# A change to a kernel

A Trainium2 kernel in raw Bass. Each change is traced through the code before it is run; then its result is given, and at the end why.

## The inputs

The reference program's inputs, by name, type and shape:

~~~text
x: float32 [3125, 32]
src: int32 [100000]
dst: int32 [100000]
edge_attr_4: float32 [100000, 4]
L0_gnn_W1: float32 [64, 64]
L0_gnn_b1: float32 [64]
L0_gnn_W2: float32 [64, 128]
L0_gnn_b2: float32 [128]
L0_gnn_W3: float32 [128, 64]
L0_gnn_b3: float32 [64]
L0_gnn_W4: float32 [64, 32]
L0_gnn_b4: float32 [32]
L2_gnn_weight: float32 [32, 32]
L2_gnn_bias: float32 [32]
L3_gnn_Wl1: float32 [32, 256]
L3_gnn_Wr1: float32 [32, 256]
L3_gnn_att1: float32 [8, 32]
L3_gnn_b1: float32 [32]
L3_gnn_g1: float32 [32]
L3_gnn_be1: float32 [32]
L3_gnn_Wl2: float32 [32, 256]
L3_gnn_Wr2: float32 [32, 256]
L3_gnn_att2: float32 [8, 32]
L3_gnn_b2: float32 [32]
L3_gnn_g2: float32 [32]
L3_gnn_be2: float32 [32]
L3_gnn_Wl3: float32 [32, 256]
L3_gnn_Wr3: float32 [32, 256]
L3_gnn_att3: float32 [8, 32]
L3_gnn_b3: float32 [32]
L3_gnn_g3: float32 [32]
L3_gnn_be3: float32 [32]
~~~

## The kernel

This version passes the check below. Parts that the changes do not touch are left out, as marked.

~~~python
from contextlib import ExitStack
import numpy as np
import concourse.bass as bass
from concourse import mybir
ALU = mybir.AluOpType
ACT = mybir.ActivationFunctionType
AX = mybir.AxisListType
F32 = mybir.dt.float32
BF16 = mybir.dt.bfloat16
I32 = mybir.dt.int32
F16 = mybir.dt.float16
P = 128
N = 3125
C = 32
E = 100000
W = -(-N // P)
LAST = N - (W - 1) * P
BLOCK = 256
BLOCKS = -(-E // BLOCK)
STEPS = -(-(BLOCKS + W - 1) // 8) * 8
SLOTS = 2 * STEPS
G = SLOTS // 8
HALF = G // 2
ROWS = 4
NO_NODE = 8191
HID = 64
H = 8
HC = H * C
LAYERS = 3
PIECES = 16
PIECE = 4
CHUNK = PIECES * PIECE
CHUNKS = SLOTS // CHUNK
Q = SLOTS // PIECES
LAG = 10
SPAN = 512
FOLD = SPAN // P
GROUPS = -(-W // FOLD)
# ... lines 39 to 44 left out
TAB = C + 3 * C // 2
ZC = HC + H
HK = C + 1
PC = H * HK
# ... lines 49 to 52 left out
def build(nc, x, edge_blocks, L0, W_gcn, b_gcn, gat, out):
    with ExitStack() as ctx:
        def sb(name, shape, dt=F32):
            return ctx.enter_context(nc.sbuf_tensor(name, shape, dt))
        def sem(name):
            return ctx.enter_context(nc.semaphore(name))
# ... lines 59 to 64 stand in the diff
        XQ = sb("XQ", [P, QUADS * P])
        T1 = XQ[:, 0:W * C].rearrange("p (w c) -> p w c", c=C)
        T2 = sb("T2", [P, W, C])
        nodecol = sb("nodecol", [P, 12, W])
        acc = sb("acc", [P, W, 272])
        idx = sb("idx", [P, SLOTS], I32)
        dloc = sb("dloc", [P, SLOTS])
        region0 = sb("region0", [P, SLOTS * H])
# ... lines 73 to 77 left out
        packed = sb("packed", [1, G], I32)
        rows = sb("rows", [P, 3, 8, TAB])
        x0_dram = nc.dram_tensor("x0_dram", [P, W * C], F32).ap()
        hot = sb("hot", [P, 2, 8, P])
        turned = sb("turned", [P, 2, 8 * P], BF16)
# ... lines 83 to 88 stand in the diff
        iota = sb("iota", [P, P])
        ones = sb("ones", [P, P])
        w1 = sb("w1", [P, P])
        w2 = sb("w2", [P, 2, P])
        w3 = sb("w3", [P, HID])
        w4 = sb("w4", [HID, C])
        bcol = sb("bcol", [P, 2])
# ... lines 96 to 112 left out
        ahead = sb("ahead", [1, 2, H, PIECES + 1])
        behind = sb("behind", [1, 2, H, PIECES + 1])
# ... lines 115 to 140 left out
        tabparts = tabf.bitcast(BF16).rearrange("p (w c) -> p w c", w=W)
# ... lines 142 to 146 left out
        step_win = accf[:, 3500:3500 + STEPS + 4]
        step_blk = accf[:, 3930:3930 + STEPS + 4]
        step_tmp = accf[:, 4360:4360 + STEPS + 4]
        o0, o1, o2 = region0[:, :], region1[:, :], region2[:, :]
        spreads = [t.rearrange("p (q r h) -> p q r h", q=Q, r=PIECES) for t in (o0, accf[:, 0:SLOTS * H])]
        blocks_i = o1[:, 0:4 * 1024].bitcast(I32).rearrange("p (g r) -> p g r", g=4)
        blocks_f = o2[:, 0:4 * 1024].rearrange("p (g r) -> p g r", g=4)
# ... lines 154 to 160 left out
        srchot = o1[:, 0:8 * (P + W)].bitcast(BF16).rearrange("p (r j c) -> p r j c", r=2, j=8)
        gone = o2[:, 4 * 1024:4 * 1024 + SLOTS]
        last = o2[:, 4 * 1024 + SLOTS:4 * 1024 + 2 * SLOTS]
        sltmp = xT[:, :, :].rearrange("p a b -> p (a b)")[:, 0:SLOTS]
        nodeT = o2[0:HID, 0:W * P]
# ... lines 166 to 171 stand in the diff
        rows4 = [rows[:, 0, :, :], rows[:, 1, :, :]] + [o0[:, 5120 + 640 * k:5120 + 640 * (k + 1)].rearrange(
            "p (j c) -> p j c", j=8) for k in range(2)]
        parts4 = [r.rearrange("p j c -> p (j c)").bitcast(BF16).rearrange("p (j c) -> p j c", j=8) for r in rows4]
        dhot = [o2[:, 1024 * k:1024 * (k + 1)].rearrange("p (j n) -> p j n", j=8) for k in range(2)]
        picked = [o2[:, 2048 + 1792 * k:2048 + 1792 * (k + 1)].rearrange("p (j g c) -> p j g c", j=8, g=GROUPS)
# ... lines 177 to 179 left out
        h1 = o1[:, 0:512]
        h2 = o1[:, 512:1536]
        h3 = o1[:, 1536:1536 + 8 * (HID + 1)].rearrange("p (j c) -> p j c", j=8)
# ... lines 183 to 188 left out
        hotb = o1[:, 2560:3584].bitcast(BF16).rearrange("p (b j n) -> p b j n", b=2, j=8)
        rowparts = [rows[:, b, :, :].rearrange("p j c -> p (j c)").bitcast(BF16).rearrange("p (j c) -> p j c", j=8)
# ... lines 191 to 200 left out
        YC = accf[:, 0:QUADS * P]
# ... lines 202 to 217 left out
        flags_turned = sem("flags_turned")
        flags_copied = sem("flags_copied")
        table_ready = sem("table_ready")
        table_stored = sem("table_stored")
        idx_made = sem("idx_made")
# ... lines 223 to 229 stand in the diff
        att_spread = sem("att_spread")
        halves_in = [sem(f"halves_in{b}") for b in range(2)]
# ... lines 232 to 235 left out
        d_made, lasts_made, e_made = sem("d_made"), sem("lasts_made"), sem("e_made")
        weight_made, fall_made, fdiag_made = sem("weight_made"), sem("fall_made"), sem("fdiag_made")
# ... lines 238 to 250 stand in the diff
        h3_summed, h3_made = sem("h3_summed"), sem("h3_made")
        agg_summed = sem("agg_summed")
        acc_added = sem("acc_added")
        src_abs, src_hot, grp_hot = sem("src_abs"), sem("src_hot"), sem("grp_hot")
        degree_step, degree_summed = sem("degree_step"), sem("degree_summed")
        r_made, r_stored = sem("r_made"), sem("r_stored")
# ... lines 257 to 261 left out
        rows_in4 = [sem(f"rows_in{q}") for q in range(4)]
# ... lines 263 to 274 left out
        xq_turned, xq_made, squared = sem("xq_turned"), sem("xq_made"), sem("squared")
        scaled, norm_turned, x_given, tab_copied = sem("scaled"), sem("norm_turned"), sem("x_given"), sem("tab_copied")
# ... lines 277 to 301 stand in the diff
        def piece_slots(g):
            c, n = g // 8, piece_of(g)
            return [CHUNK * c + PIECE * n + j for j in range(4)] + [CHUNK * c + CHUNK // 2 + PIECE * n + j for j in range(4)]
        def rows_there(l, g):
            n = l * G + g
            return rows_in3[n % 3], 16 * sum(8 - k % 2 for k in range(n % 3, n + 1, 3))
# ... lines 308 to 315 stand in the diff
        def pool_attention(pool, l):
            pool.wait_ge(table_stored, 16 * (l + 4))
            for g in range(G):
# ... lines 319 to 322 left out
                for j, s in enumerate(piece_slots(g)[0:8 - g % 2]):
                    pool.indirect_dma_start(
                        rows[:, n % 3, j, :], None, table,
                        bass.IndirectOffsetOnAxis(ap=idx[:, s:s + 1], axis=0)).then_inc(rows_in3[n % 3], 16)
        def pool_convolution(pool, pas):
            pool.wait_ge(table_stored, 16 * (pas + 1))
            for p_, g in enumerate(PLAIN):
# ... lines 330 to 332 left out
                for j in range(8):
                    pool.indirect_dma_start(
                        rows4[at % 4][:, j, :], None, table,
                        bass.IndirectOffsetOnAxis(ap=idx[:, 8 * g + j:8 * g + j + 1], axis=0)).then_inc(rows_in4[at % 4], 16)
        @block.gpsimd
        def _(pool):
# ... lines 339 to 345 left out
            pool.iota(lastmask[:, :], [[0, 1]], 0, 1, allow_small_or_imprecise_dtypes=True).then_inc(consts_made, 1)
            pool.iota(lane[:, :], [[0, 1]], 0, 1, allow_small_or_imprecise_dtypes=True).then_inc(consts_made, 1)
            pool.wait_ge(steps_made, 1)
            for g in range(4):
                pool.indirect_dma_start(
                    blocks_i[:, g, :], None, edge_blocks,
                    bass.IndirectOffsetOnAxis(ap=block_no[:, g:g + 1], axis=0)).then_inc(blocks_in, 16)
# ... lines 353 to 358 left out
        def window_of(eng, code, k):
            return nc.s_assert_within(eng.snap((code >> (5 * k)) & 31), 0, W - 1,
                                      skip_runtime_bounds_check_because="DVE clamps the windows that it packs")
        def load_windows(sp, codes, at, b):
            code = sp.value_load(codes[0:1, at], min_val=0, max_val=(1 << 20) - 1)
            for k in range(4):
                w = window_of(sp, code, k)
                sp.dma_start(xwin[:, b, k, :], table[bass.ds(w * P, P), C:TAB].bitcast(BF16)
# ... lines 367 to 386 stand in the diff
                b, c, n = g % 2, g // 8, piece_of(g)
                if l * G + g >= 2:
                    sp.wait_ge(x_made, 4 * (l * G + g - 1))
                load_windows(sp, packed2, slice(g, g + 1), b)
                for half in range(2):
                    at = 512 * (n % 2)
                    sp.dma_start(turned[:, b, 512 * half:512 * (half + 1)],
                                 turned_dram[8 * c + 4 * half + n // 2, :, at:at + 512]).then_inc(halves_in[b], 16)
            def hot_for(k):
# ... lines 396 to 398 left out
                for half in range(2):
                    at = 512 * (n % 2)
                    sp.dma_start(hot[:, b, 4 * half:4 * half + 4, :].rearrange("p j n -> p (j n)"),
                                 hot_dram[8 * c + 4 * half + n // 2, :, at:at + 512]).then_inc(hot_in[b], 16)
            def numbers_for(c):
                if c >= CHUNKS:
                    return
                at = l * CHUNKS + c
                if at >= 2:
                    sp.wait_ge(bt1_made, FOLD * (at - 1))
                first = CHUNK * c + CHUNK // 2 + 4 * PIECE + PIECE - 1
                sp.dma_start(rline1[at % 2].rearrange("p (n e) -> p n e", n=4),
                             r_dram.rearrange("a (f e) -> (a f) e", f=2)[first:first + 13:4, :].partition_broadcast(P)
                             ).then_inc(r1_in[at % 2], 16)
# ... lines 413 to 423 left out
        def sp_convolution(sp, pas):
            sp.wait_ge(table_stored, 16 * (pas + 1))
            for d, g in enumerate(DENSE):
# ... lines 427 to 434 left out
                sp.dma_start(dhot[b].rearrange("p j n -> p (j n)"), hot_dram[g, :, :]).then_inc(dhot_in[b], 16)
# ... lines 436 to 440 left out
        def _(sp):
# ... lines 442 to 446 left out
            sp.dma_start(dst_i[0:BLOCKS - full * P, full * BLOCK:(full + 1) * BLOCK],
                         edge_blocks[full * P:BLOCKS, BLOCK:2 * BLOCK]).then_inc(edges_in, 16)
            sp.dma_start(X[:, 0:W - 1, :], x[0:(W - 1) * P, :].rearrange("(w p) c -> p w c", p=P)).then_inc(x_in, 16)
            sp.dma_start(X[0:LAST, W - 1, :], x[(W - 1) * P:N, :]).then_inc(x_in, 16)
            sp.wait_ge(r_made, 1)
# ... lines 452 to 460 stand in the diff
            sp_convolution(sp, 2)
            for l in range(LAYERS):
                store_table(sp, 3 + l)
                if l == 0:
                    sp.dma_start(x0_dram, X[:, :, :].rearrange("p w c -> p (w c)")).then_inc(x0_stored, 16)
                sp_attention(sp, l)
            sp.wait_ge(x0_stored, 16)
            sp.wait_ge(bt1_made, FOLD * CHUNKS * LAYERS)
            sp.dma_start(T2[:, :, :].rearrange("p w c -> p (w c)"), x0_dram).then_inc(x0_in, 16)
            sp.wait_ge(table_ready, 4 + LAYERS)
            sp.dma_start(out[0:(W - 1) * P, :].rearrange("(w p) c -> p w c", p=P), X[:, 0:W - 1, :]).then_inc(out_stored, 16)
            sp.dma_start(out[(W - 1) * P:N, :], X[0:LAST, W - 1, :]).then_inc(out_stored, 16)
# ... lines 473 to 484 left out
        for l, (Wl, Wr, att, bias, gamma, beta) in enumerate(gat):
# ... lines 486 to 491 left out
            weights += [(attrow[l][:, :], flat.partition_broadcast(P))]
            weights += [(chan[l][q * C:(q + 1) * C, k:k + 1], v.rearrange("(p a) -> p a", a=1))
                        for q in range(4) for k, v in enumerate((bias, gamma, beta))]
            weights += [(brow[l][:, k, :], v.partition_broadcast(P)) for k, v in enumerate((bias, gamma, beta))]
# ... lines 496 to 536 stand in the diff
                n = 8 - g % 2
                act.activation(xs[:, (g // 8) % 2, g % 8, 0:n, 0:C], rows[:, (l * G + g) % 3, 0:n, 0:C], ACT.Copy).then_inc(xs_kept, 1)
            def turn(g):
                act.wait_ge(x_made, 4 * (l * G + g + 1))
                act.activation(xT[:, g % 2, :], ps[:, XT, :], ACT.Copy).then_inc(xt_ready, 1)
            def leaky(g, t):
# ... lines 543 to 545 left out
                for side in range(2):
                    act.activation(rz[g % 2][:, 2 * t + side, :], ps[:, Z + side, :], ACT.Relu).then_inc(rz_made, 1)
            def weights_of(k):
# ... lines 549 to 551 left out
                to = px[k % 2].rearrange("p (a j) c -> p a j c", a=2)
                act.activation(to[:, :, :, PC:PC + H],
                               endmax.rearrange("p (j a r) -> p a j r", j=4, a=2)[:, :, :, H * n:H * n + H],
                               ACT.Copy).then_inc(pm_made, 1)
# ... lines 556 to 606 left out
        def _(act):
# ... lines 608 to 629 left out
            for to, of in ((XQ[:, 0:512], ps[:, 2, :]), (XQ[:, 512:768], ps[:, 3, 0:256]), (XQ[0:C, 768:896], ps[0:C, 3, 256:384])):
                act.activation(to, of, ACT.Copy).then_inc(xq_made, 1)
            for l in range(LAYERS):
# ... lines 633 to 637 left out
                for n in range(YT):
                    c = min(4, 2 * W - 4 * n) * P
                    act.wait_ge(y_turned, l * YT + n + 1)
                    act.activation(yT[:, 512 * n:512 * n + c], ps[:, 1 + n % 6, 0:c], ACT.Copy).then_inc(y_copied, 1)
# ... lines 642 to 646 left out
                if l < LAYERS - 1:
                    act.wait_ge(scaled, 2 * l + 2)
# ... lines 649 to 714 stand in the diff
                d = dbase + i // 4
                b = d % 2
                pe.wait_ge(bt_made, FOLD * (d + 1))
                if 4 * dbase + i > 1:
                    pe.wait_ge(picked_made, 4 * dbase + i - 1)
                for j in range(2):
                    at = (2 * (i % 4) + j) * P
                    for k in range(FOLD):
                        n = len(range(k, W, FOLD)) * C
                        for s in range(3):
                            mm = pe.matmul(ps[:, GB + i % 2, 224 * j:224 * j + n], bt[b][:, k, at:at + P],
                                           tabparts[:, k::FOLD, (2 + s) * C:(3 + s) * C],
                                           start=(k == 0 and s == 0), stop=(k == FOLD - 1 and s == 2),
                                           skip_group_check=True)
# ... lines 729 to 776 left out
            if pas == 1:
                pe.matmul(ps[:, DEG, 0:W], zeros[:, 0:P], zeros[:, 0:W], start=False, stop=True,
                          skip_group_check=True).then_inc(degree_summed, 1)
        def pe_attention(pe, l):
            def rows_in(g):
                b = g % 2
                pe.wait_ge(xt_ready, l * G + g)
                pe.wait_ge(halves_in[b], 32 * (l * HALF + g // 2 + 1))
                pe.wait_ge(xwin_in[b], 64 * ((l + 1) * HALF + g // 2 + 1))
                pe.wait_ge(*rows_there(l, g))
                if g % 2 == 1:
                    pe.wait_ge(one_kept, (l * G + g) // 2 + 1)
                for j in range(4):
                    for s in range(3):
                        for side in range(2):
                            q, at = 64 * side, 4 * side + j
                            if at < 7 or g % 2 == 0:
                                m1 = pe.matmul(ps[q:q + C, XT, j * P:(j + 1) * P],
                                               rowparts[(l * G + g) % 3][:, at, 2 * C + s * C:2 * C + (s + 1) * C], identb[:, :],
                                               start=(s == 0), stop=(s == 2))
                            elif s == 0:
                                m3 = pe.matmul(ps[q:q + C, XT, j * P:(j + 1) * P], xs[:, (g // 8) % 2, g % 8, 7, 0:C],
                                               ident[:, :], start=True, stop=True)
                                m3.then_inc(x_made, 1)
                            m2 = pe.matmul(ps[q + C:q + 2 * C, XT, j * P:(j + 1) * P],
                                           xwin[:, b, 2 * side + j // 2, s * C:(s + 1) * C],
                                           turned[:, b, at * P:(at + 1) * P], start=(s == 0), stop=(s == 2))
                            if j == 3 and s == 2:
                                if side == 0 or g % 2 == 0:
                                    m1.then_inc(x_made, 1)
                                m2.then_inc(x_made, 1)
# ... lines 808 to 823 left out
            def logits(pair):
                m = pair[0] % 8 // 2
                pe.wait_ge(rz_made, 4 * (l * G + pair[1]) + 4)
                for t in range(2):
                    for g in pair:
                        for side in range(2):
                            at = 64 * side + 32 * (g % 2)
                            pe.matmul(ps[at:at + 32, LG, :], attblk[l][:, t, (3 - m) * H:(7 - m) * H],
                                      rz[g % 2][:, 2 * t + side, :], start=False, stop=(m == 3 and t == 1),
                                      skip_group_check=True).then_inc(l_summed, 1)
            def read_one(g):
                c, m = g // 8, g % 8 // 2
                at = l * CHUNKS + c
                pe.wait_ge(bt1_made, FOLD * (at + 1))
                if l * G + g > 1:
                    pe.wait_ge(one_picked, (l * G + g) // 2)
                for k in range(FOLD):
                    cols = len(range(k, W, FOLD)) * C
                    for s in range(3):
                        mm = pe.matmul(ps[:, AG, 272:272 + cols], bt1[at % 2][:, k, m, :],
                                       tabC[:, k::FOLD, s * C:(s + 1) * C], start=(k == 0 and s == 0),
                                       stop=(k == FOLD - 1 and s == 2), skip_group_check=True)
                mm.then_inc(one_read, 1)
# ... lines 847 to 942 left out
        def pe_attention_out(pe, l):
# ... lines 944 to 952 left out
            for n in range(YT):
# ... lines 954 to 960 left out
                for k in range(4 * n, min(4 * n + 4, 2 * W)):
                    w, t = k // 2, k % 2
                    to = ps[:, 1 + n % 6, (k % 4) * P:(k % 4 + 1) * P]
# ... lines 964 to 978 left out
            for i in range(QUADS):
                mm = pe.transpose(ps[:, 3 + i // 4, (i % 4) * P:(i % 4 + 1) * P], YC[:, i * P:(i + 1) * P], ident[:, :])
                if i in (3, QUADS - 1):
# ... lines 982 to 993 stand in the diff
            pe.wait_ge(blocks_floated, 1)
# ... lines 995 to 1002 left out
            for n in range(2 * Q // 4):
                spread = spreads[n // (Q // 4)].rearrange("p q r h -> p q (r h)")
                if n >= 8:
                    pe.wait_ge(flags_copied, n - 7)
# ... lines 1007 to 1009 left out
            pe.wait_ge(flags_copied, 2 * Q // 4)
# ... lines 1011 to 1028 left out
        def wide(ap, cols):
            return ap.unsqueeze(2).broadcast_to([ap.shape[0], ap.shape[1], cols])
        def down(ap, k):
            return ap.unsqueeze(1).broadcast_to([ap.shape[0], k, ap.shape[1]])
        @block.vector
        def _(v):
# ... lines 1035 to 1039 left out
            def tt(o, a, b, op):
                link(v.tensor_tensor(o, a, b, op))
            def ts(o, a, s1, s2, op0, op1=ALU.bypass):
                link(v.tensor_scalar(o, a, s1, s2, op0, op1))
            def stt(o, a, s_, b, op0, op1):
                link(v.scalar_tensor_tensor(o, a, s_, b, op0, op1))
            def cp(o, a):
                link(v.tensor_copy(o, a))
# ... lines 1048 to 1069 left out
            def give_table(of, first=False):
# ... lines 1071 to 1073 left out
                else:
                    v.sem_inc(x_given, 1)
                cp(hi, of)
                tt(T2[:, :, :], of, hi, ALU.subtract)
                cp(mid, T2[:, :, :])
                tt(lo, T2[:, :, :], mid, ALU.subtract)
                v.sem_inc(table_ready, 1)
# ... lines 1081 to 1100 stand in the diff
            v.memset(X[:, W - 1, :], 0.0).then_inc(x_zeroed, 1)
            v.memset(zeros[:, :], 0.0).then_inc(zeros_made, 1)
# ... lines 1103 to 1107 left out
            v.sem_inc(counts_made, 1)
            before, blk0, blk1, steps, some = (win[:, k, :] for k in range(1, 6))
# ... lines 1110 to 1137 left out
            v.sem_inc(steps_made, 1)
            ts(step_tmp, step_win, float(W - 1), None, ALU.min)
            quad = step_tmp[0:1, 0:STEPS].rearrange("p (g k) -> p g k", k=4)
            code = win[0:1, :, :].rearrange("p a b -> p (a b)")[:, 0:G]
# ... lines 1142 to 1147 left out
            for b in range(2):
                code = codes[:, b, :, :]
# ... lines 1150 to 1154 left out
            for g in range(4):
                cp(blocks_f[:, g, :], blocks_i[:, g, :])
            v.sem_inc(blocks_floated, 1)
# ... lines 1158 to 1163 stand in the diff
                for r, to in enumerate((src, dstf, prevf, nextf)):
                    v.wait_ge(slots_turned, 2 * g + r // 2 + 1)
# ... lines 1166 to 1176 left out
            for flag, to in ((prevf, spreads[0]), (last, spreads[1])):
                of = flag.rearrange("p (c r q) -> p c q r", c=CHUNKS, r=PIECES)
                to = to.rearrange("p (c q) r h -> p c q r h", c=CHUNKS)
# ... lines 1180 to 1182 left out
            v.sem_inc(flags_spread, 1)
            cp(idx[:, :], src)
            v.sem_inc(idx_made, 1)
# ... lines 1186 to 1192 left out
            ts(slint, slint, 9, None, ALU.arith_shift_right)
            cp(grp, slint)
            ones_of = grp.rearrange("p (c a b m j) -> p c a b m j", c=CHUNKS, a=2, b=2, m=4)[:, :, 1, 1, :, PIECE - 1]
            for c in range(CHUNKS):
# ... lines 1197 to 1202 stand in the diff
                tt(at, at, w1less[q * C:(q + 1) * C, :], ALU.subtract)
            ts(lastmask[:, :], lastmask[:, :], float(LAST), None, ALU.is_lt)
            cp(identb[:, :], ident[:, :])
# ... lines 1206 to 1210 left out
            v.sem_inc(weights_made, 1)
            v.wait_ge(x_in, 32)
            give_table(X[:, :, :], True)
            v.wait_ge(table_stored, 16)
# ... lines 1215 to 1243 stand in the diff
            ts(most, count, 1.0, None, ALU.max)
            link(v.reciprocal(inv, most))
            cp(rs, most)
            ts(empty[:, :], count, 0.0, -BIG, ALU.is_equal, ALU.mult)
# ... lines 1248 to 1258 left out
            def gcn(pas):
# ... lines 1260 to 1263 left out
                def found(g):
                    code = v.value_load(packed[0:1, g:g + 1], min_val=0, max_val=(1 << 20) - 1)
# ... lines 1266 to 1296 left out
                windows = {}
# ... lines 1298 to 1404 left out
            def attention(l):
                def found(k):
                    code = v.value_load(packed2[0:1, k:k + 1], min_val=0, max_val=(1 << 20) - 1)
# ... lines 1408 to 1626 left out
    rows = [_np.concatenate([src, _np.zeros(pad, src.dtype)]), _np.concatenate([dst, none[1:]]),
            _np.concatenate([none[:1], dst, none[1:]])[:-1], _np.concatenate([dst[1:], none])]
# ... lines 1629 to 1639 left out
~~~

## The check

Each version is built for the chip and then run in the instruction-level simulator with its race detector on. The run must end, and the outputs must be finite and agree with the reference within bounds. A version can fail by a data race, a semaphore race, a deadlock, NaN or inf, wrong values, a read of memory that it has not written, or a refusal by the build. The simulator fills memory that was never written with NaN and refuses most reads of bytes that still belong to an earlier tile.

## Change 1, to the kernel above

~~~diff
--- before.py
+++ after.py
@@ -59,6 +59,7 @@
         ps = ctx.enter_context(nc.psum_tensor("ps", [P, 8, 512], F32))
         table = nc.dram_tensor("table", [W * P, TAB], F32).ap()
         turned_dram = nc.dram_tensor("turned_dram", [G, P, 8 * P], BF16).ap()
+        d_dram = nc.dram_tensor("d_dram", [STEPS, BLOCK], F16).ap()
         r_dram = nc.dram_tensor("r_dram", [STEPS, BLOCK], F16).ap()
         hot_dram = nc.dram_tensor("hot_dram", [G, P, 8 * P], F32).ap()
         X = sb("X", [P, W, C])
@@ -83,6 +84,7 @@
         xwin = sb("xwin", [P, 2, 4, 3 * C], BF16)
         gmask = sb("gmask", [P, 2, 8, GROUPS])
         lanes = sb("lanes", [P, FOLD])
+        below = sb("below", [P, 4])
         xT = sb("xT", [P, 2, 512])
         ident = sb("ident", [P, P])
         identb = sb("identb", [P, P], BF16)
@@ -166,6 +168,15 @@
         grp = src
         r_int = T1[:, :, :].rearrange("p w c -> p (w c)")[:, 0:BLOCK].bitcast(I32)
         r_half = rows[:, 2, :, :].rearrange("p j c -> p (j c)").bitcast(F16)[:, 0:4 * BLOCK].rearrange("p (g r) -> p g r", g=4)
+        d_half = rows[:, 1, :, :].rearrange("p j c -> p (j c)").bitcast(F16)[:, 0:4 * BLOCK].rearrange("p (g r) -> p g r", g=4)
+        tab0 = o0[:, 0:W * 48].bitcast(BF16).rearrange("p (w c) -> p w c", w=W)
+        cand0 = o0[:, 1200:1200 + GROUPS * C].rearrange("p (g c) -> p g c", g=GROUPS)
+        bt0 = [o0[:, 1424 + 2048 * k:1424 + 2048 * (k + 1)].bitcast(BF16).rearrange("p (k n e) -> p k n e", k=FOLD, n=8)
+               for k in range(2)]
+        rline0 = [o0[:, 5520 + 512 * k:5520 + 512 * (k + 1)].bitcast(F16) for k in range(2)]
+        one0 = o0[:, 6544:6544 + 2 * C].rearrange("p (b c) -> p b c", b=2)
+        dline = [o1[:, 2560 + 512 * k:2560 + 512 * (k + 1)].bitcast(F16) for k in range(2)]
+        spanhot0 = o2[:, 5760:5760 + G * GROUPS // 2].bitcast(BF16).rearrange("p (s g) -> p s g", s=G)
         rline = [o0[:, 512 * k:512 * (k + 1)].bitcast(F16) for k in range(2)]
         bt = [o0[:, 1024 + 2048 * k:1024 + 2048 * (k + 1)].bitcast(BF16).rearrange("p (k e) -> p k e", k=FOLD)
               for k in range(2)]
@@ -223,7 +234,11 @@
         gathered = [sem(f"gathered{b}") for b in range(2)]
         rows_in3 = [sem(f"rows_in3_{b}") for b in range(3)]
         x0_stored, x0_in = sem("x0_stored"), sem("x0_in")
-        hot_made, hotb_made = sem("hot_made"), sem("hotb_made")
+        hot_made = sem("hot_made")
+        d_in = [sem(f"d_in{b}") for b in range(2)]
+        r0_in = [sem(f"r0_in{b}") for b in range(2)]
+        bt0_made, one0_read, one0_picked, one0_kept = sem("bt0_made"), sem("one0_read"), sem("one0_picked"), sem("one0_kept")
+        x0_made, tab0_kept = sem("x0_made"), sem("tab0_kept")
         hot_stored = [sem(f"hot_stored{b}") for b in range(2)]
         hot_in = [sem(f"hot_in{q}") for q in range(2)]
         firsts_made, firsts_spread = sem("firsts_made"), sem("firsts_spread")
@@ -238,13 +253,10 @@
         weight_turned, lasts_turned, endmax_copied = sem("weight_turned"), sem("lasts_turned"), sem("endmax_copied")
         fall_spread = sem("fall_spread")
         pm_made, att_summed, att_added = sem("pm_made"), sem("att_summed"), sem("att_added")
-        hot_turned = sem("hot_turned")
         turned_made = sem("turned_made")
         turned_stored = [sem(f"turned_stored{b}") for b in range(2)]
         turned_in = [sem(f"turned_in{b}") for b in range(2)]
         xwin_in = [sem(f"xwin_in{b}") for b in range(2)]
-        xd_summed = sem("xd_summed")
-        x_turned = sem("x_turned")
         xT_copied = sem("xT_copied")
         h1_summed, h1_made = sem("h1_summed"), sem("h1_made")
         h2_summed, h2_made = sem("h2_summed"), sem("h2_made")
@@ -277,25 +289,6 @@
         h3_biased, linked = sem("h3_biased"), sem("linked")
         out_stored = sem("out_stored")
         block = ctx.enter_context(nc.Block())
-        def pipelined(eng, both, front, back):
-            front(0, 0)
-            with eng.Fori(0, HALF - 1) as i:
-                both((i, 1), (i, 0))
-                both((i + 1, 0), (i, 1))
-            both((HALF - 1, 1), (HALF - 1, 0))
-            back(HALF - 1, 1)
-        def pipelined_by_three(eng, steps):
-            end = HALF - 1
-            steps((0, 0), None, None, None)
-            steps((0, 1), (0, 0), None, None)
-            steps((1, 0), (0, 1), (0, 0), None)
-            with eng.Fori(0, HALF - 2) as i:
-                steps((i + 1, 1), (i + 1, 0), (i, 1), (i, 0))
-                steps((i + 2, 0), (i + 1, 1), (i + 1, 0), (i, 1))
-            steps((end, 1), (end, 0), (end - 1, 1), (end - 1, 0))
-            steps(None, (end, 1), (end, 0), (end - 1, 1))
-            steps(None, None, (end, 1), (end, 0))
-            steps(None, None, None, (end, 1))
         n_gat = {3 + l: l for l in range(LAYERS)}
         def piece_of(g):
             return 4 * (g % 2) + g % 8 // 2
@@ -308,8 +301,9 @@
         def pool_edges(pool):
             pool.wait_ge(table_stored, 16)
             for g in range(G):
-                pool.wait_ge(x_turned, g + 1)
-                for j in range(8):
+                if g >= 2:
+                    pool.wait_ge(x0_made, g - 1)
+                for j in range(7):
                     pool.indirect_dma_start(
                         rows[:, g % 2, j, :], None, table,
                         bass.IndirectOffsetOnAxis(ap=idx[:, 8 * g + j:8 * g + j + 1], axis=0)).then_inc(gathered[g % 2], 16)
@@ -367,20 +361,51 @@
                              ).then_inc(xwin_in[b], 16)
         def sp_pass0(sp):
             sp.wait_ge(table_stored, 16)
-            def front(i, b):
-                sp.wait_ge(xd_summed, 2 * i + b + 1)
-                load_windows(sp, packed, bass.ds(2 * i + b, 1), b)
-            def back(i, b):
-                sp.wait_ge(turned_made, 2 * i + b + 1)
-                sp.wait_ge(hot_made, 2 * i + b + 1)
-                sp.dma_start(turned_dram[bass.ds(2 * i + b, 1), :, :].rearrange("a p c -> (a p) c"),
-                             turned[:, b, :]).then_inc(turned_stored[b], 16)
-                sp.dma_start(hot_dram[bass.ds(2 * i + b, 1), :, :].rearrange("a p c -> (a p) c"),
-                             hot[:, b, :, :].rearrange("p j n -> p (j n)")).then_inc(hot_stored[b], 16)
-            pipelined(sp, lambda f, k: (front(*f), back(*k)), front, back)
+            sp.wait_ge(r_stored, 128)
+            sp.wait_ge(flags_copied, 2 * Q // 4)
+            def numbers_for(g):
+                if g >= G:
+                    return
+                b = g % 2
+                if g >= 2:
+                    sp.wait_ge(turned_made, g - 1)
+                sp.dma_start(dline[b], d_dram[4 * g:4 * g + 4, :].rearrange("a r -> (a r)").partition_broadcast(P)
+                             ).then_inc(d_in[b], 16)
+            def sources_for(c):
+                if c >= CHUNKS:
+                    return
+                if c >= 2:
+                    sp.wait_ge(bt0_made, FOLD * (c - 1))
+                first = CHUNK * c + 7
+                sp.dma_start(rline0[c % 2].rearrange("p (n e) -> p n e", n=8),
+                             r_dram.rearrange("a (f e) -> (a f) e", f=2)[first:first + 57:8, :].partition_broadcast(P)
+                             ).then_inc(r0_in[c % 2], 16)
+            def windows_for(g):
+                if g >= G:
+                    return
+                if g >= 2:
+                    sp.wait_ge(x0_made, g - 1)
+                load_windows(sp, packed, slice(g, g + 1), g % 2)
+            def stores_for(g):
+                b = g % 2
+                sp.wait_ge(turned_made, g + 1)
+                sp.dma_start(turned_dram[g, :, :], turned[:, b, :]).then_inc(turned_stored[b], 16)
+                sp.wait_ge(hot_made, g + 1)
+                sp.dma_start(hot_dram[g, :, :], hot[:, b, :, :].rearrange("p j n -> p (j n)")).then_inc(hot_stored[b], 16)
+            sources_for(0)
+            for g in range(2):
+                numbers_for(g)
+                windows_for(g)
+            sources_for(1)
+            for g in range(G):
+                numbers_for(g + 2)
+                stores_for(g)
+                windows_for(g + 2)
+                if g % 8 == 5:
+                    sources_for(g // 8 + 2)
             for b in range(2):
-                sp.wait_ge(turned_stored[b], 16 * (HALF + 1))
-                sp.wait_ge(hot_stored[b], 16 * (HALF + 1))
+                sp.wait_ge(turned_stored[b], 16 * HALF)
+                sp.wait_ge(hot_stored[b], 16 * HALF)
         def sp_attention(sp, l):
             sp.wait_ge(table_stored, 16 * (l + 4))
             def rows_for(g):
@@ -452,9 +477,9 @@
             for g in range(4):
                 ns = min(P, STEPS - P * g)
                 sp.dma_start(r_dram[P * g:P * g + ns, :], r_half[0:ns, g, :]).then_inc(r_stored, 16)
+                sp.dma_start(d_dram[P * g:P * g + ns, :], d_half[0:ns, g, :]).then_inc(r_stored, 16)
             store_table(sp, 0)
             sp_pass0(sp)
-            sp.wait_ge(r_stored, 64)
             store_table(sp, 1)
             sp_convolution(sp, 1)
             store_table(sp, 2)
@@ -496,41 +521,16 @@
             weights += [(wstk[l][q * C:(q + 1) * C, t, :], Wl[:, (4 * t + q) * C:(4 * t + q + 1) * C])
                         for q in range(4) for t in range(2)]
         def act_pass0(act):
-            def front(i, b):
-                g = 2 * i + b
-                act.wait_ge(hot_turned, g + 1)
-                act.wait_ge(turned_stored[b], 16 * (i + 1))
-                act.activation(turned[:, b, :], ps[:, 0:2, :].rearrange("p k c -> p (k c)"), ACT.Copy
-                               ).then_inc(turned_made, 1)
-            def front2(i, b):
-                act.wait_ge(x_turned, 2 * i + b + 3)
-                act.activation(xT[:, b, :], ps[:, 3, :], ACT.Copy).then_inc(xT_copied, 1)
-            def widen(i, b, again):
-                g = 2 * i + b
-                act.wait_ge(hotb_made, g + 1)
-                if again:
-                    act.wait_ge(agg_summed, g - 1)
-                act.wait_ge(hot_stored[b], 16 * (i + 1))
-                act.activation(hot[:, b, :, :], hotb[:, b, :, :], ACT.Copy).then_inc(hot_made, 1)
-            def back(i, b):
-                g = 2 * i + b
-                act.wait_ge(h1_summed, g + 1)
-                act.activation(h1, ps[:, 4, :], ACT.Relu, bias=bcol[:, 0:1]).then_inc(h1_made, 1)
-            def back2(i, b):
-                g = 2 * i + b
-                act.wait_ge(h2_summed, g + 1)
-                act.activation(h2, ps[:, 5:7, :].rearrange("p k c -> p (k c)"), ACT.Relu, bias=bcol[:, 1:2]
-                               ).then_inc(h2_made, 1)
-            def steps(ahead, f, k, behind):
-                if k:
-                    back(*k)
-                    back2(*k)
-                if f:
-                    front2(*f)
-                    widen(*f, behind is not None)
-                if ahead:
-                    front(*ahead)
-            pipelined_by_three(act, steps)
+            for s in range(G + 1):
+                if s > 0:
+                    act.wait_ge(h1_summed, s)
+                    act.activation(h1, ps[:, 4, :], ACT.Relu, bias=bcol[:, 0:1]).then_inc(h1_made, 1)
+                    act.wait_ge(h2_summed, s)
+                    act.activation(h2, ps[:, 5:7, :].rearrange("p k c -> p (k c)"), ACT.Relu, bias=bcol[:, 1:2]
+                                   ).then_inc(h2_made, 1)
+                if s < G:
+                    act.wait_ge(x0_made, s + 1)
+                    act.activation(xT[:, s % 2, :], ps[:, 0, :], ACT.Copy).then_inc(xT_copied, 1)
         def act_attention(act, l):
             def keep(g):
                 act.wait_ge(*rows_there(l, g))
@@ -649,66 +649,77 @@
                     for p_, a, b in ((P, 0, 768), (C, 768, 896)):
                         act.activation(XQ[0:p_, a:b], YC[0:p_, a:b], ACT.Identity, bias=chan[l][0:p_, 2:3]).then_inc(xq_made, 1)
             act_root(act, 5 + LAYERS)
-        def pe_dst_rows(pe, b, bank):
-            for j in range(8):
-                q = 64 * (j % 2) + C
-                for s in range(3):
-                    mm = pe.matmul(ps[q:q + C, bank, (j // 2) * P:(j // 2 + 1) * P],
-                                   xwin[:, b, j // 2, s * C:(s + 1) * C], turned[:, b, j * P:(j + 1) * P],
-                                   start=(s == 0), stop=(s == 2))
-            mm.then_inc(xd_summed, 1)
-        def pe_src_rows(pe, b, bank):
-            for j in range(8):
-                q = 64 * (j % 2)
-                for s in range(3):
-                    mm = pe.matmul(ps[q:q + C, bank, (j // 2) * P:(j // 2 + 1) * P],
-                                   rowparts[b][:, j, 2 * C + s * C:2 * C + (s + 1) * C], identb[:, :],
-                                   start=(s == 0), stop=(s == 2))
-            mm.then_inc(x_turned, 1)
         def pe_pass0(pe):
-            def front_a(i, b):
-                pe.wait_ge(hotb_made, 2 * i + b + 1)
-                for j in range(8):
-                    mm = pe.matmul(ps[:, j // 4, (j % 4) * P:(j % 4 + 1) * P], hotb[:, b, j, :], identb[:, :],
+            def read_one(g):
+                c, n = g // 8, g % 8
+                pe.wait_ge(bt0_made, FOLD * (c + 1))
+                if g > 0:
+                    pe.wait_ge(one0_picked, g)
+                for k in range(FOLD):
+                    cols = len(range(k, W, FOLD)) * C
+                    for s in range(3):
+                        mm = pe.matmul(ps[:, 1, 0:cols], bt0[c % 2][:, k, n, :], tab0[:, k::FOLD, s * C:(s + 1) * C],
+                                       start=(k == 0 and s == 0), stop=(k == FOLD - 1 and s == 2), skip_group_check=True)
+                mm.then_inc(one0_read, 1)
+            def rows_in(g):
+                b = g % 2
+                pe.wait_ge(xT_copied, g)
+                pe.wait_ge(turned_made, g + 1)
+                pe.wait_ge(xwin_in[b], 64 * (g // 2 + 1))
+                pe.wait_ge(gathered[b], 112 * (g // 2 + 1))
+                pe.wait_ge(one0_kept, g + 1)
+                for i in range(4):
+                    for s in range(3):
+                        for j in (2 * i, 2 * i + 1):
+                            q, at = 64 * (j % 2), slice(i * P, (i + 1) * P)
+                            if j < 7:
+                                pe.matmul(ps[q:q + C, 0, at], rowparts[b][:, j, 2 * C + s * C:2 * C + (s + 1) * C],
+                                          identb[:, :], start=(s == 0), stop=(s == 2))
+                            elif s == 0:
+                                pe.matmul(ps[q:q + C, 0, at], one0[:, b, :], ident[:, :], start=True, stop=True)
+                            mm = pe.matmul(ps[q + C:q + 2 * C, 0, at], xwin[:, b, i, s * C:(s + 1) * C],
+                                           turned[:, b, j * P:(j + 1) * P], start=(s == 0), stop=(s == 2))
+                mm.then_inc(x0_made, 1)
+            def first_layer(g):
+                pe.wait_ge(xT_copied, g + 1)
+                pe.matmul(ps[:, 4, :], w1[:, :], xT[:, g % 2, :], start=True, stop=True).then_inc(h1_summed, 1)
+            def second_layer(g):
+                pe.wait_ge(h1_made, g + 1)
+                for q in range(2):
+                    mm = pe.matmul(ps[:, 5 + q, :], w2[64 * q:64 * q + 64, q, :], h1[64 * q:64 * q + 64, :],
                                    start=True, stop=True)
-                mm.then_inc(hot_turned, 1)
-            def front_b(i, b):
-                pe.wait_ge(turned_made, 2 * i + b + 1)
-                pe.wait_ge(xwin_in[b], 64 * (i + 1))
-                pe_dst_rows(pe, b, 3)
-            def front_c(i, b):
-                pe.wait_ge(gathered[b], 128 * (i + 1))
-                pe_src_rows(pe, b, 3)
-            def back_a(i, b):
-                g = 2 * i + b
-                pe.wait_ge(xT_copied, g + 1)
-                pe.matmul(ps[:, 4, :], w1[:, :], xT[:, b, :], start=True, stop=True).then_inc(h1_summed, 1)
-            def back_b(i, b):
-                pe.wait_ge(h1_made, 2 * i + b + 1)
-                for q in range(2):
-                    mm = pe.matmul(ps[:, 5 + q, :], w2[:, q, :], h1, start=True, stop=True)
                 mm.then_inc(h2_summed, 1)
-            def back_c(i, b):
-                pe.wait_ge(h2_made, 2 * i + b + 1)
+            def third_layer(g):
+                pe.wait_ge(h2_made, g + 1)
                 for j in range(8):
                     at = (j % 2) * 512 + (j // 2) * P
                     mm = pe.matmul(ps[:, 7, j * HID:(j + 1) * HID], h2[:, at:at + P], w3[:, :], start=True, stop=True)
                 mm.then_inc(h3_summed, 1)
-            def back_d(i, b):
-                pe.wait_ge(h3_made, 2 * i + b + 1)
-                pe.wait_ge(hot_made, 2 * i + b + 1)
-                pe.wait_ge(acc_added, 8 * i + 4 * b + 1)
+            def sums(g):
+                pe.wait_ge(h3_made, g + 1)
+                pe.wait_ge(hot_made, g + 1)
+                pe.wait_ge(acc_added, 4 * g)
                 for j in range(8):
                     k = j // 2
-                    mm = pe.matmul(ps[:, 2, k * (HID + 1):(k + 1) * (HID + 1)], hot[:, b, j, :], h3[:, j, :],
+                    mm = pe.matmul(ps[:, 2, k * (HID + 1):(k + 1) * (HID + 1)], hot[:, g % 2, j, :], h3[:, j, :],
                                    start=(j % 2 == 0), stop=(j % 2 == 1))
                 mm.then_inc(agg_summed, 1)
-            def steps(ahead, f, k, behind):
-                for step, group in ((back_a, k), (front_b, f), (back_d, behind), (back_b, k), (front_c, f),
-                                    (front_a, ahead), (back_c, k)):
-                    if group:
-                        step(*group)
-            pipelined_by_three(pe, steps)
+            pe.wait_ge(tab0_kept, 1)
+            read_one(0)
+            read_one(1)
+            for s in range(G + 2):
+                if 0 <= s - 1 < G:
+                    first_layer(s - 1)
+                if s + 2 < G:
+                    read_one(s + 2)
+                if s >= 2:
+                    sums(s - 2)
+                if 0 <= s - 1 < G:
+                    second_layer(s - 1)
+                if s < G:
+                    rows_in(s)
+                if 0 <= s - 1 < G:
+                    third_layer(s - 1)
         def pe_convolution(pe, pas):
             base, dbase = (pas - 1) * NP, (pas - 1) * ND
             def read(i):
@@ -982,12 +993,6 @@
                     mm.then_inc(norm_turned, 1)
         @block.tensor
         def _(pe):
-            pe.sem_inc(xd_summed, 2)
-            pe.sem_inc(x_turned, 2)
-            for b in range(2):
-                pe.sem_inc(turned_stored[b], 16)
-                pe.sem_inc(hot_stored[b], 16)
-            pe.sem_inc(acc_added, 1)
             pe.wait_ge(consts_made, 7)
             pe.wait_ge(counts_made, 1)
             pe.matmul(ps[:, 0, 0:W - 1], ones[:, :], win[:, 0, 1:W], start=True, stop=True).then_inc(counts_summed, 1)
@@ -1081,20 +1086,6 @@
             def out_parts():
                 return [(slice(0, 16), ps[:, 7, :].rearrange("p (w c) -> p w c", c=C)),
                         (slice(16, W), ps[:, 0, 0:(W - 16) * C].rearrange("p (w c) -> p w c", c=C))]
-            def make_hot(i, b, to, made, line=iota[:, :]):
-                v.tensor_tensor(to[:, b, :, :], wide(dloc[:, bass.ds(16 * i + 8 * b, 8)], P),
-                                down(line, 8), ALU.is_equal).then_inc(made, 1)
-            def add_steps(pas, i, b, banks, cols, between=()):
-                g = pas * G + 2 * i + b
-                code = v.value_load(packed[0:1, bass.ds(2 * i + b, 1)], min_val=0, max_val=(1 << 20) - 1)
-                windows = [window_of(v, code, k) for k in range(4)]
-                v.wait_ge(agg_summed, g + 1)
-                for k, w in enumerate(windows):
-                    at = acc[:, bass.ds(w, 1), 0:cols].rearrange("p a c -> p (a c)")
-                    v.wait_ge(acc_added, 4 * g + k + 1)
-                    v.tensor_tensor(at, at, banks[k], ALU.add).then_inc(acc_added, 1)
-                    if k < len(between):
-                        between[k]()
             for t in [w1[:, :], w2[:, :, :]] + [w[:, :, :] for w in wcat] + [w[:, :, :] for w in attblk] + [w[:, :] for w in linblk]:
                 v.memset(t, 0.0).then_inc(weights_zeroed, 1)
             v.memset(dst_i[:, (BLOCKS // P) * BLOCK:], NO_NODE).then_inc(x_zeroed, 1)
@@ -1158,6 +1149,9 @@
             for g in range(4):
                 ts(r_int, blocks_i[:, g, 0:BLOCK], SPAN - 1, None, ALU.bitwise_and)
                 cp(r_half[:, g, :], r_int)
+            ts(below[:, :], step_win[:, STEPS:STEPS + 4], -float(P), None, ALU.mult)
+            for g in range(4):
+                ts(d_half[:, g, :], blocks_f[:, g, BLOCK:2 * BLOCK], below[:, g:g + 1], None, ALU.add)
             v.sem_inc(r_made, 1)
             for g in range(4):
                 ns = min(P, STEPS - P * g)
@@ -1197,6 +1191,7 @@
                 tt(spanhot[:, 4 * c:4 * c + 4, :], wide(ones_of[:, c, :], GROUPS), down(iota[:, 0:GROUPS], 4), ALU.is_equal)
             for k in range(FOLD):
                 ts(lanes[:, k:k + 1], lane[:, 0:1], float(P * k), None, ALU.add)
+            tt(spanhot0, wide(grp.rearrange("p (g j) -> p g j", j=8)[:, :, 7], GROUPS), down(iota[:, 0:GROUPS], G), ALU.is_equal)
             v.wait_ge(weights_in, 16 * len(weights))
             for q in (1, 3):
                 at = w1[q * C:(q + 1) * C, (q // 2) * HID:(q // 2 + 1) * HID]
@@ -1215,29 +1210,79 @@
             v.wait_ge(flags_copied, 2 * Q // 4)
             link(v.memset(acc[:, :, 0:HID + 1], 0.0))
             link(v.memset(h3[:, :, HID:HID + 1], 1.0))
-            def bias0(i, b):
-                g = 2 * i + b
+            cp(ps[:, 3, 0:P], iota[:, :])
+            v.tensor_copy(tab0, tabparts[:, :, 2 * C:5 * C]).then_inc(tab0_kept, 1)
+            def turned0(g):
+                b = g % 2
+                v.wait_ge(d_in[b], 16 * (g // 2 + 1))
+                if g >= 2:
+                    v.wait_ge(x0_made, g - 1)
+                    v.wait_ge(turned_stored[b], 16 * (g // 2))
+                v.tensor_scalar(turned[:, b, :], dline[b], lanes[:, 0:1], None, ALU.is_equal).then_inc(turned_made, 1)
+            def hot0(g):
+                b = g % 2
+                if g == 0:
+                    v.wait_ge(tab0_kept, 1)
+                if g >= 2:
+                    v.wait_ge(agg_summed, g - 1)
+                    v.wait_ge(hot_stored[b], 16 * (g // 2))
+                v.tensor_tensor(hot[:, b, :, :], wide(dloc[:, 8 * g:8 * g + 8], P), down(ps[:, 3, 0:P], 8),
+                                ALU.is_equal).then_inc(hot_made, 1)
+            def stationary0(c, k):
+                if k == 0:
+                    v.wait_ge(r0_in[c % 2], 16 * (c // 2 + 1))
+                    if c >= 2:
+                        v.wait_ge(one0_read, 8 * (c - 1))
+                v.tensor_scalar(bt0[c % 2][:, k, :, :].rearrange("p n e -> p (n e)"), rline0[c % 2], lanes[:, k:k + 1],
+                                None, ALU.is_equal).then_inc(bt0_made, 1)
+            def pick0(g):
+                v.wait_ge(one0_read, g + 1)
+                if g > 0:
+                    v.wait_ge(one0_kept, g)
+                v.tensor_tensor(cand0, ps[:, 1, 0:GROUPS * C].rearrange("p (g c) -> p g c", g=GROUPS),
+                                wide(spanhot0[:, g, :], C), ALU.mult).then_inc(one0_picked, 1)
+                v.wait_ge(one0_picked, g + 1)
+                if g >= 2:
+                    v.wait_ge(x0_made, g - 1)
+                v.tensor_reduce(one0[:, g % 2, :], cand0.rearrange("p g c -> p c g"), AX.X, ALU.add).then_inc(one0_kept, 1)
+            def bias0(g):
                 v.wait_ge(h3_summed, g + 1)
+                if g > 0:
+                    v.wait_ge(agg_summed, g)
                 v.tensor_tensor(h3[:, :, 0:HID], ps[:, 7, :].rearrange("p (j c) -> p j c", j=8),
                                 down(b3row[:, :], 8), ALU.add).then_inc(h3_biased, 1)
                 v.wait_ge(h3_biased, g + 1)
                 v.tensor_scalar(h3[:, :, 0:HID], h3[:, :, 0:HID], 0.0, None, ALU.max).then_inc(h3_made, 1)
-            def steps0(ahead, f, k, behind):
-                if ahead:
-                    if k:
-                        v.wait_ge(hot_turned, 2 * ahead[0] + ahead[1] - 1)
-                        v.wait_ge(hot_made, 2 * ahead[0] + ahead[1] - 1)
-                    make_hot(*ahead, hotb, hotb_made)
-                if behind:
-                    add0(*behind)
-                if k:
-                    bias0(*k)
-            def add0(i, b):
-                add_steps(0, i, b, [ps[:, 2, k * (HID + 1):(k + 1) * (HID + 1)] for k in range(4)], HID + 1)
-            pipelined_by_three(v, steps0)
-            v.wait_ge(acc_added, 4 * G + 1)
+            def add0(g):
+                code = v.value_load(packed[0:1, g:g + 1], min_val=0, max_val=(1 << 20) - 1)
+                windows = [window_of(v, code, k) for k in range(4)]
+                v.wait_ge(agg_summed, g + 1)
+                for k, w in enumerate(windows):
+                    at = acc[:, bass.ds(w, 1), 0:HID + 1].rearrange("p a c -> p (a c)")
+                    if g + k > 0:
+                        v.wait_ge(acc_added, 4 * g + k)
+                    v.tensor_tensor(at, at, ps[:, 2, k * (HID + 1):(k + 1) * (HID + 1)], ALU.add).then_inc(acc_added, 1)
+            turned0(0)
+            for k in range(FOLD):
+                stationary0(0, k)
+            pick0(0)
+            pick0(1)
+            for s in range(G + 2):
+                if s >= 2:
+                    bias0(s - 2)
+                if s + 1 < G:
+                    turned0(s + 1)
+                if s + 2 < G:
+                    pick0(s + 2)
+                if s >= 2:
+                    add0(s - 2)
+                if s < G:
+                    hot0(s)
+                if 2 <= s % 8 < 6 and s // 8 + 1 < CHUNKS:
+                    stationary0(s // 8 + 1, s % 8 - 2)
+            v.wait_ge(acc_added, 4 * G)
             for b in range(2):
-                v.wait_ge(hot_stored[b], 16 * (HALF + 1))
+                v.wait_ge(hot_stored[b], 16 * HALF)
             v.sem_inc(small_asked, 1)
             count, most, inv, rs, dis, out_rs = (nodecol[:, k, :] for k in (0, 1, 3, 4, 5, 7))
             cp(count, acc[:, :, HID])
~~~

### Trace

**1. Hunks in order.**
- Adds DRAM `d_dram` and SBUF `below`.
- Adds views: `d_half` in `rows[:, 1]`; `tab0`, `cand0`, `bt0`, `rline0`, `one0` in o0; `dline` in o1; `spanhot0` in o2.
- Swaps semaphores (`hotb_made`, `hot_turned`, `xd_summed`, `x_turned` go; `d_in`, `r0_in`, `bt0_made`, `one0_*`, `x0_made`, `tab0_kept` come). The pipeline helpers go.
- Pool gathers 7 slots per group instead of 8.
- SP pass 0 is unrolled. It loads `dline`, `rline0` and windows, and stores `turned` and `hot`. Four extra stores raise `r_stored` to 128.
- - ACT pass 0 is unrolled, with xT taken from bank 0.
- PE pass 0: bank 0 holds rows, 1 the read, 2 sums, 4 to 7 the layers. The seeding `sem_inc`s go.
- DVE makes `turned`, `hot`, `bt0`, `one0`, the bias and the adds, with a copy of iota in bank 3.

**2. Sizes.** W=25, STEPS=416, SLOTS=832, G=104, HALF=52, CHUNKS=13, GROUPS=7. Region o0 has 6656 words: `tab0` 0–1200, `cand0` to 1424, `bt0` to 5520, `rline0` to 6544, `one0` to 6608. It fits. `spanhot0` takes 364 words from 5760, past `last`, which ends at 5760; it ends at 6124. Whether a left-out view lies there is not printed. `below` adds 16 bytes per partition.

**3. Is `d_dram` right in value?** `below` is `step_win[:, STEPS:STEPS+4]` times -128, and `d_half` is dst plus that, in F16. Integers up to 2048 are exact, and larger ones cannot round into 0..127. Slot 8g+j is step 4g+j//2, half j%2, so flattening `d_dram[4 * g:4 * g + 4, :]` gives columns j*128+e. Comparing with `lanes[:, 0:1]` gives the transposed one-hot. The filling of the last four columns of `step_win` is left out. Values close on the printed lines.

**4. Is the eighth source right?** `first = 64c+7`, slice to first+57 by 8, gives half rows 64c+7 … 64c+63. For c=12 the last is 831, inside 832. The four folds contract r against lane+128k; columns are 224 for k=0 and 192 for the others, and group 6 gets only w=24. `spanhot0[:, g, :]` selects the group, and the reduction leaves [P, 32]. Slot 7 is then placed by an fp32 identity matmul. The shapes agree.

**5. Does the schedule start?** PE runs `read_one(0)`, then `read_one(1)`, which needs `one0_picked` 1. DVE supplies it after `turned0(0)` and four `stationary0`. At s=0 DVE does `turned0(1)`, then `pick0(2)`, which needs `one0_read` 3 and `x0_made` 1. PE's `read_one(2)` needs `one0_picked` 2, already given by `pick0(1)`, and `rows_in(0)` needs `one0_kept` 1. Both are met, so `hot0(0)` follows. SP's `stores_for(0)` gets `hot_made` 1 and then `turned_stored[0]` reaches 16, which `turned0(2)` at s=1 needs.

**6. Middle and end.** At PE step s, `sums(s-2)` needs `h3_made` s-1 from `bias0(s-2)`, the first thing in DVE's step s. `acc_added` 4(s-2) comes from `add0(s-3)`, one DVE step earlier. Chunk c's `bt0` is made at s = 8(c-1)+2 … +5, ahead of `read_one(8c)` at s = 8c-2. `sources_for(2)` at g=5 needs `bt0_made` 4, already there. At s=104 and 105 only the tails remain, among them the three layers of group 103, `sums(102)` and `sums(103)`, with `acc_added` ending at 416 = 4*G. The removed seeds match the new `16 * HALF` totals. No cycle appears on the printed lines.

**7. Are PSUM reuses ordered?** Bank 0: `rows_in(g)` waits `xT_copied` g. Bank 1: `read_one(g)` waits `one0_picked` g. Bank 2: `sums` waits `acc_added` 4g. Bank 4: `first_layer(g)` follows `second_layer(g-1)`, which waited on `h1_made` g. Banks 5 and 6: `third_layer(g-1)` waited on `h2_made` g before `second_layer(g)` in program order. Bank 7: `sums(s-2)` waits `h3_made` before `third_layer(s-1)`. Bank 3 is touched by DVE alone after the copy, and `hot0` has one PSUM input, which VectorE allows. The split K=64 matmuls use different row tiles but write different banks, so the Trainium skill's warning on two row tiles in one bank does not apply.

**8. Are the SBUF reuses ordered?** `turned[b]` is overwritten after `x0_made` g-1 and `turned_stored[b]`. `hot[b]` waits `agg_summed` g-1 and `hot_stored[b]`. `dline[b]` waits `turned_made` g-1. `one0[g%2]` waits `x0_made` g-1. `xT[s%2]` follows `h1_summed` s, beyond the s-1 needed. `h3` waits `agg_summed` g. `dline` lies over `blocks_i`, whose last printed read precedes `r_made`. Those hold.

**9. Who releases `d_half`?** It is `rows[:, 1, :, :]`, words 0–511 of that buffer. SP reads it: `sp.dma_start(d_dram[...], d_half[0:ns, g, :]).then_inc(r_stored, 16)`, four times, then `store_table(sp, 0)`. Pool writes the same bytes at g=1: `rows[:, g % 2, j, :]` for j = 0..6, words 0–559. Which wait lies between? `pool_edges` opens with `pool.wait_ge(table_stored, 16)`, and `if g >= 2` exempts g=0 and g=1 from `x0_made`. So the first write of `rows[:, 1]` has only the table store in front of it.

**10. Does `table_stored` imply that the `d_half` reads ended?** The one printed wait on `r_stored` is `sp.wait_ge(r_stored, 128)` in `sp_pass0`, after `store_table(sp, 0)` has been issued. It orders SP's later reads of `d_dram`, and Pool does not take part. The table DMA comes later on the same SP queue, but the Trainium skill's DMA page says completion is not FIFO per issuing engine: a later DMA's semaphore says nothing general about an earlier one on other engines. On one engine and queue, a later completion does show the earlier read finished, but k can differ between these DMAs. DVE's path to `table_ready` goes through `r_made` and not `r_stored`. Before the change only `r_half`, in `rows[:, 2]`, was stored there; pass 0 gathers use buffers 0 and 1, so the hazard is new. Left-out Pool lines before the call could carry a wait; none printed does.

**11. Weighing.** Values, deadlock and PSUM come out clean on the printed lines. The one open pair is the `d_half` store reading `rows[:, 1]` against Pool's gather for g=1 writing it. In time the stores would likely finish first, so values would stay right; the order is missing and a race detector is expected to report it. What could rescue the version is a detector that treats SP's queue as ordered, or an unprinted wait. Forecast: a data race between a DMA read and a gather write in SBUF.

Verdict before the run: it fails with a data race (chance of passing: 42 in 100).

### Result

The version passed the check. It also gave the right result on a Trainium2 chip.

## Why change 1 passed

A near version failed with a data race:

~~~text
RaceCondition: Single-core race (core 0)
WRITE(region0) without proper synchronization with prior op READ(region0) which is PE instruction #77, but this WRITE is only synchronized with PE instructions through #33. The current op is SDMA packets on HWDGE queue of SP (qSPDynamicHW) engines 0,1,2,3,4,5,6,7,8,9,10,11,12,13,14,15 (#13 on engine 0).
Prior Instruction I-50810 :  PE Matmult out=[dt.float32@ps_set+1408:[[4096, 128], [1, 128]]] in=[dt.float32@ident_set:[[128, 128], [1, 128]], dt.float32@region0_set+5504:[[6656, 128], [1, 128]]] start_tensor_calc=True stop_tensor_calc=True is_transpose=True tile_size=(128, 128) tile_position=(0, 0)  update:S[flags_turned]++1
[cut]
~~~

From that version to this one:

~~~diff
--- before.py
+++ after.py
@@ -363,4 +363,5 @@
             sp.wait_ge(table_stored, 16)
             sp.wait_ge(r_stored, 128)
+            sp.wait_ge(flags_copied, 2 * Q // 4)
             def numbers_for(g):
                 if g >= G:
~~~

The easiest place to break is the first `rline0` load. `spreads[0]` is `o0`, the whole of `region0`, and PE transposes it in blocks of 128 words. `rline0[0]` covers words 5520 to 6032 of the same region. The near version's message names a PE transpose reading `region0` from 5504 for 128 words, an overlap of 112 words. The write is an SP-queue DMA, likely `sources_for(0)`.

The other waits in front of it do not cover those reads. `r_stored` follows `r_made`, which DVE raises before it fills the spreads. `table_stored` goes back to a `table_ready` that DVE raises after `flags_spread`. That orders DVE's writing of the spreads, not PE's later reading. DVE has its own `v.wait_ge(flags_copied, 2 * Q // 4)` before it writes `tab0`, but a wait on DVE holds nothing on SP.

The two versions differ only by `sp.wait_ge(flags_copied, 2 * Q // 4)`. With Q = 52 it asks for 26 copies, and PE's loop runs `2 * Q // 4` = 26 trips, 13 of them on `o0`. The chip result is a separate run, and it was right.

The trace in hindsight. Step 10 went wrong with "k can differ between these DMAs", which was never computed. `ns` is 128, 128, 128 and 32, all multiples of 16. By the DMA page's rule for choosing k, each `d_half` store likely uses all 16 engines. That page also says that within one queue of one engine a later descriptor's completion guarantees that earlier ones have finished reading, and step 10 itself cites this. If the table store also uses 16 engines, which is likely, `table_stored` covers the reads of `rows[:, 1]`. Step 11 should not have ranked this pair as the expected race; the passing version has no such fault by its run.

Steps 2 and 8 missed the real risk. For `o0`, step 2 only added up sizes, and step 8 checked reuse inside the new loop and, outside it, only `dline` over `blocks_i`. Neither asked who last read `region0`. The printed `spreads = [...]` with `o0`, and `spreads[n // (Q // 4)]` in PE's loop, show it, and the added SP wait closes it. Step 5 also has a small false order, without effect on the verdict: `stores_for` issues the `turned` store before it waits for `hot_made`, so `turned_stored[0]` does not depend on `hot0(0)`.

To carry over. When a change puts a DMA target over a scratch region, find the region's last reader on every engine and check that the engine issuing the DMA waits for it; before calling two DMAs of one queue unordered, work out k from the shapes and ask whether the earlier one only reads.
